# A change to a kernel

A Trainium2 kernel in Tile. Each change is traced through the code before it is run; then its result is given, and at the end why.

## The inputs

From the reference program:

~~~python
kernel_name = 'mk_gps_d4_gnn_r32_a7efb1'
~~~

The reference program's inputs, by name, type and shape:

~~~text
x: float32 [3125, 256]
src: int32 [50000]
dst: int32 [50000]
edge_attr_32: float32 [50000, 32]
edge_type_4: int32 [50000]
edge_weight: float32 [50000]
L0_gnn_self_W: float32 [256, 256]
L0_gnn_self_b: float32 [256]
L0_gnn_rel_W: float32 [4, 256, 256]
L0_mix_W_qk: float32 [2, 256, 256]
L0_mix_b_qk: float32 [2, 256]
L0_mix_W_v: float32 [256, 256]
L0_mix_b_v: float32 [256]
L0_mix_gamma: float32 [256]
L0_mix_beta: float32 [256]
L0_ffn_gate_w: float32 [256, 8]
L0_ffn_gate_b: float32 [8]
L0_ffn_w1: float32 [8, 256, 1024]
L0_ffn_b1: float32 [8, 1024]
L0_ffn_w2: float32 [8, 1024, 256]
L0_ffn_b2: float32 [8, 256]
L1_gnn_lin_W: float32 [256, 256]
L1_gnn_att_src: float32 [4, 64]
L1_gnn_att_dst: float32 [4, 64]
L1_gnn_lin_edge_W: float32 [256, 32]
L1_gnn_att_edge: float32 [4, 64]
L1_gnn_bias: float32 [256]
L1_mix_kln_weight: float32 [8, 1, 32]
L1_mix_kln_bias: float32 [8, 1, 32]
L1_mix_vln_weight: float32 [8, 1, 32]
L1_mix_vln_bias: float32 [8, 1, 32]
L1_ffn_Wr: float32 [256, 8]
L1_ffn_br: float32 [8]
L1_ffn_W1: float32 [8, 256, 512]
L1_ffn_b1: float32 [8, 512]
L1_ffn_W2: float32 [8, 512, 256]
L1_ffn_b2: float32 [8, 256]
L1_ffn_gamma: float32 [256]
L1_ffn_beta: float32 [256]
L2_gnn_W: float32 [256, 256]
L2_gnn_bias: float32 [256]
L2_gnn_gamma: float32 [256]
L2_gnn_beta: float32 [256]
L2_mix_t: float32 [4]
L2_mix_w_qkv: float32 [256, 384]
L2_mix_mem_kv: float32 [2, 4, 32, 4]
L2_mix_w_out: float32 [128, 256]
L2_mix_b_out: float32 [256]
L2_mix_g_out: float32 [256]
L2_mix_g_pre: float32 [256]
L2_ffn_router_w1: float32 [256, 128]
L2_ffn_router_b1: float32 [128]
L2_ffn_router_w2: float32 [128, 6]
L2_ffn_router_b2: float32 [6]
L2_ffn_expert_w1: float32 [6, 256, 256]
L2_ffn_expert_b1: float32 [6, 256]
L2_ffn_expert_w2: float32 [6, 256, 256]
L2_ffn_expert_b2: float32 [6, 256]
L2_ffn_expert_w3: float32 [6, 256, 256]
L2_ffn_expert_b3: float32 [6, 256]
L3_gnn_W_l: float32 [256, 256]
L3_gnn_b_l: float32 [256]
L3_gnn_W_r: float32 [256, 256]
L3_gnn_gamma: float32 [256]
L3_gnn_beta: float32 [256]
L3_mix_ln1_g: float32 [256]
L3_mix_ln1_b: float32 [256]
L3_mix_Wx: float32 [256, 256]
L3_mix_bx: float32 [256]
L3_mix_Wq: float32 [32, 4]
L3_mix_Wk: float32 [32, 4]
L3_mix_Wv: float32 [32, 32]
L3_mix_Wo: float32 [256, 256]
L3_mix_bo: float32 [256]
L3_mix_ln2_g: float32 [256]
L3_mix_ln2_b: float32 [256]
L3_mix_W1: float32 [256, 1024]
L3_mix_b1: float32 [1024]
L3_mix_W2: float32 [1024, 256]
L3_mix_b2: float32 [256]
L3_ffn_W_gat: float32 [256, 16]
L3_ffn_att_src: float32 [4, 4]
L3_ffn_att_dst: float32 [4, 4]
L3_ffn_b_gat: float32 [16]
L3_ffn_ln_gamma: float32 [16]
L3_ffn_ln_beta: float32 [16]
L3_ffn_W1: float32 [4, 256, 512]
L3_ffn_b1: float32 [4, 512]
L3_ffn_W2: float32 [4, 512, 256]
L3_ffn_b2: float32 [4, 256]
L3_ffn_edge_index: int32 [2, 32768]
~~~

## The kernel

This version passes the check below. Parts that the changes do not touch are left out, as marked.

~~~python
import numpy as np
import concourse.bass as bass
import concourse.tile as tile
from concourse import mybir
from concourse.masks import make_identity
F32 = mybir.dt.float32
BF16 = mybir.dt.bfloat16
F32R = mybir.dt.float32r
I32 = mybir.dt.int32
AF = mybir.ActivationFunctionType
OP = mybir.AluOpType
AX = mybir.AxisListType
PSUM = bass.MemoryType.PSUM
ENGINES = [e for e in mybir.EngineType if e != mybir.EngineType.Unassigned]
DRAM = bass.MemoryType.DRAM
P = 128
N = 3125
T = 25
NP = T * P
TAIL = N - (T - 1) * P
D = 256
E1 = 50000
C1 = -(-E1 // P)
E2 = 32768
C2 = E2 // P
EG = 98
# ... lines 27 to 31 left out
GROUPS = [(t, min(4, T - t)) for t in range(0, T, 4)]
CAP = 489
AHEAD = 12
HALO = 40
CB = 16
# ... lines 37 to 39 left out
NX = 6
# ... lines 41 to 45 left out
def near(c, nt=T):
    return range(max(0, (c - 3) >> 4), min(nt - 1, (c + 3) >> 4) + 1)
def window(c, nt=T):
    ts = near(c, nt)
# ... lines 50 to 52 left out
def chain(*gens):
    for g in gens:
        for v in g:
            yield v
def drive(*gens):
    live = list(gens)
    while live:
        for g in list(live):
            for _ in range(g[1]):
                try:
                    next(g[0])
                except StopIteration:
                    live.remove(g)
                    break
def beside(main, *others):
    for i, _ in enumerate(main):
# ... lines 69 to 71 left out
def bcast_rows(ap, n, parts=P):
# ... lines 73 to 75 left out
class Net:
# ... lines 77 to 80 left out
        self.one_hots = 8
        self.pump = self.product = self.px = None
        self.wide = False
    def ps(self, n=512, name="mm", parts=P):
        return self.psum.tile([P, 512], F32, name=name)[:parts, :n]
# ... lines 86 to 91 left out
        last = len(pairs) - 1
# ... lines 93 to 97 left out
    def evac(self, out, in_):
        self.flip ^= 1
        if self.flip:
            self.nc.scalar.copy(out, in_)
        else:
            self.nc.vector.tensor_copy(out, in_)
    def load(self, pool, name, ap, shape=None, dtype=F32, tag=None):
        t = pool.tile(list(shape or ap.shape), dtype, name=tag or name)
        self.nc.sync.dma_start(t, ap)
        return t
# ... lines 108 to 128 left out
    def ln_rows(self, pool, src, dst, name, n=T):
# ... lines 130 to 133 left out
    def transpose_group(self, src, dst, t0, n, copy=None):
# ... lines 135 to 140 left out
    def norm_rows(self, t0, n, act=False):
# ... lines 142 to 157 left out
    def turn(self, t0, n, act=False):
        self.transpose_group(lambda t: self.xn[:, t, :], self.xnT, t0, n, self.nc.scalar.copy if act else None)
    def norm_tiles(self, t0, n, act=False):
# ... lines 161 to 176 left out
        for t0, n in GROUPS:
            self.norm_tiles(t0, n)
    def norm_after(self, *done, then=None):
        for t0, n in GROUPS:
# ... lines 181 to 188 left out
    def col_max(self, pool, src, f, name, extra=None):
# ... lines 190 to 213 left out
        nc.vector.tensor_reduce(mx, s, axis=AX.X, op=OP.max)
        nc.vector.tensor_tensor(oh, s, mx[:, :, None].to_broadcast(full), op=OP.is_lt)
        nc.vector.scalar_tensor_tensor(oh, oh, float(e), iota, op0=OP.mult, op1=OP.add)
        nc.vector.tensor_reduce(ix, oh, axis=AX.X, op=OP.min)
# ... lines 218 to 221 left out
        iota = self.iota_e(pool, n, e, name)
# ... lines 223 to 237 left out
        self.nc.gpsimd.iota(i, pattern=[[0, n], [1, e]], base=0, channel_multiplier=0)
# ... lines 239 to 244 left out
        nc.vector.tensor_reduce(m, s, axis=AX.X, op=OP.max)
        nc.vector.tensor_sub(s, s, b)
        nc.scalar.activation(s, s, AF.Exp)
        nc.vector.tensor_reduce(m, s, axis=AX.X, op=OP.add)
# ... lines 249 to 252 left out
    def routing(self, pool, s, e, name):
        nc = self.nc
        full = [P, T, e]
        o1, o2, w1, w2, _, _ = self.top2(pool, s, T, e, name)
# ... lines 257 to 261 left out
    def block_mask(self, pool, name, parts, cols, pw, cw, c0=0):
# ... lines 263 to 267 left out
        base = pw * (c0 // cw)
        nc.gpsimd.affine_select(v, v, pattern=[[-pw, b], [0, cw]], base=-base, channel_multiplier=1,
                                compare_op=OP.is_ge, fill=0.0)
        nc.gpsimd.affine_select(v, v, pattern=[[pw, b], [0, cw]], base=base + pw - 1, channel_multiplier=-1,
                                compare_op=OP.is_ge, fill=0.0)
# ... lines 273 to 286 left out
    def edge_rank(self, g, pool, deg=None):
# ... lines 288 to 290 left out
        if deg is not None:
            lo = pool.tile([P, n], I32, name="lo")
# ... lines 293 to 295 left out
            nc.vector.tensor_scalar(lo, g["dst"], 127, None, op0=OP.bitwise_and)
            nc.vector.tensor_scalar(hi, g["dst"], 7, None, op0=OP.logical_shift_right)
            nc.vector.tensor_copy(lof, lo)
            nc.vector.tensor_copy(hif, hi)
            pd = self.ps(T, name="acc")
# ... lines 301 to 321 left out
    def scatter(self, table, idx, src, op=None):
        kw = {} if op is None else {"compute_op": op}
# ... lines 324 to 332 left out
    def after_all(self, key, reader):
        info = mybir.DependencyInfo(mybir.DependencyClass.Sync, mybir.DependencyReason.DATA)
        for n in self.apart[key]:
            self.tc.add_manual_dep(reader.ins, n, info, reason="reads what they write")
    def zero_tables(self, name, n=NT):
        ts = []
# ... lines 339 to 344 left out
    def seg_sum(self, pool, g, table, gidx, weight, ts):
        nc = self.nc
        n = g["n"]
        G, S = {}, {}
        for i in range(n + LAG + 1):
            if i < n:
                G[i] = self.gather(pool, "G", table, gidx[:, i:i + 1], D, LAG + 3)
            c = i - LAG
            if 0 <= c < n:
                p = self.dst_row(g, c)
                e = pool.tile([P, P], F32, name="E", bufs=3)
                if weight is None:
                    nc.vector.tensor_scalar(e, p, g["dstf"][:, c:c + 1], None, op0=OP.is_equal)
                else:
                    nc.vector.tensor_scalar(e, p, g["dstf"][:, c:c + 1], weight[:, c:c + 1],
                                            op0=OP.is_equal, op1=OP.mult)
                pm = self.ps(D, name="g")
                nc.tensor.matmul(pm, e, G.pop(c), start=True, stop=True)
                S[c] = pool.tile([P, D], F32, name="S", bufs=NT + 2)
                nc.scalar.copy(S[c], pm)
            c -= 1
# ... lines 366 to 390 stand in the diff
        t = k // 2
        pair = rows_c.dtype == F32R
        if self.px is None:
            e = pool.tile([P, P], rows_c.dtype, name="E", bufs=self.one_hots)
            nc.vector.tensor_scalar(e, self.iota_row, g["dl"][:, c:c + 1], None, op0=OP.is_equal)
        else:
            if c % 4 == 0:
                m = min(4, g["n"] - c)
                A["hot"] = pool.tile([P, 4, P], F32, name="E4", bufs=self.one_hots)
                nc.vector.tensor_tensor(A["hot"][:, :m], self.io(P)[:, None, :].to_broadcast([P, m, P]),
                                        g["dl"][:, c:c + m, None].to_broadcast([P, m, P]), op=OP.is_equal)
            e = A["hot"][:, c % 4]
        if c == 0 or window(c - 1, nt) != k:
            A["sum"] = self.ps(2 * w if pair else w, name="seg")
        last = c == g["n"] - 1 or window(c + 1, nt) != k
        self.product = nc.tensor.matmul(A["sum"], e, rows_c, start=(c == 0 or window(c - 1, nt) != k), stop=last).ins
        if not last:
            return
        acc = A.pop("sum")
        def take(out, a):
            nc.scalar.copy(out, a[:, :w])
            if pair:
                nc.vector.tensor_add(out, out, a[:, w:])
        if k % 2 == 0:
            A["own"] = pool.tile([P, w], F32, name="W_own", bufs=2)
            take(A["own"], acc)
        else:
            if t == 0:
                A["side"] = pool.tile([P, w], F32, name="W_side", bufs=2)
                nc.vector.memset(A["side"][:64], 0.0)
            side, A["side"] = A["side"], pool.tile([P, w], F32, name="W_side", bufs=2)
            take(side[64:], acc[:64])
            take(A["side"][:64], acc[64:])
            own = A.pop("own")
            nc.vector.tensor_add(own, own, side)
            close(t, own)
        if k == 2 * (nt - 1):
# ... lines 428 to 438 stand in the diff
                nc.vector.memset(r[:, D:], 1.0)
        A = {}
        for i in range(n + ahead):
            if i < n:
                nc.gpsimd.indirect_dma_start(out=ring[i % len(ring)][:, :wide], out_offset=None, in_=table,
# ... lines 444 to 454 stand in the diff
        for i, t in enumerate(ts):
            v = t.rearrange("(t p) f -> p t f", p=P)[:, t0:t0 + n, :]
            if i == 0:
                nc.sync.dma_start(out, v)
# ... lines 459 to 462 left out
    def gat_tables(self, name, pool, proj, ss, sd, d):
# ... lines 464 to 466 left out
        src_t = self.dram.tile([NP, wp], F32, name=name + "src")
# ... lines 468 to 472 left out
        first = pool.tile([P, T, w], F32, name="first")
# ... lines 474 to 481 left out
        ts = []
# ... lines 483 to 487 left out
    def gat(self, pool, g, tables, d, eatt=None):
        nc = self.nc
        src_t, ts = tables
# ... lines 491 to 494 left out
        G, CUR, ATT, E, PEN, PA, MC, PM, S = ({} for _ in range(9))
# ... lines 496 to 505 left out
            e = E[c] = pool.tile([P, P], F32, name="E", bufs=3)
# ... lines 507 to 524 left out
            new = S[c] = pool.tile([P, wa + 8], F32, name="S", bufs=4)
# ... lines 526 to 580 left out
    def lin(self, t, off, dims):
        return bass.AP(tensor=t.tensor, offset=t.offset + off, ap=dims)
    def counts(self, pool, key, n, nk, base):
        nc = self.nc
        m = 512 // nk
        io = self.iota2[:, None, :nk].to_broadcast([P, m, nk])
        p = self.ps(m * nk)
        for c0 in range(0, n, m):
            w = min(m, n - c0)
            oh = pool.tile([P, m, nk], BF16, name="ct_oh", bufs=2)
            if w < m:
                nc.vector.memset(oh, 0.0)
            nc.vector.tensor_tensor(oh[:, :w], io[:, :w], key[:, c0:c0 + w, None].to_broadcast([P, w, nk]),
                                    op=OP.is_equal)
            nc.tensor.matmul(p, self.ones16, oh.rearrange("p c k -> p (c k)"), start=(c0 == 0), stop=(c0 + m >= n))
        tot = pool.tile([P, nk], F32, name="ct_t")
        one = pool.tile([P, nk], F32, name="ct_1")
        nc.vector.tensor_reduce(tot, p.rearrange("p (c k) -> p k c", k=nk), axis=AX.X, op=OP.add)
        nc.vector.memset(one, 1.0)
        nc.vector.memset(base[:, 0:1], 0.0)
        nc.vector.tensor_tensor_scan(base[:, 1:], one[:, 1:], tot[:, :nk - 1], 0.0, OP.mult, OP.add)
    def sort_places(self, pool, key, n, nk, base, place, span):
# ... lines 603 to 609 left out
        one = pool.tile([P, span], BF16, name="so_one")
# ... lines 611 to 618 left out
        for s0 in range(0, n, span):
# ... lines 620 to 630 left out
            nc.vector.tensor_scalar(bl, bi, 255, None, op0=OP.bitwise_and)
            nc.vector.tensor_copy(top[32:33], bl[32:33])
            nc.vector.tensor_sub(top[:1], cur[:1], bl[:1])
            for c0 in range(0, sn, m):
                w = min(m, sn - c0)
                flat = lambda v: v[:, c0:c0 + w].rearrange("p c k -> p (c k)")
                p = self.ps(w * nk)
                nc.tensor.matmul(p, self.ones16, flat(cum), start=True, stop=False)
                nc.tensor.matmul(p.rearrange("p (c k) -> p c k", k=nk), self.ones16,
                                 top[:, None, :].to_broadcast([P, w, nk]), start=False, stop=False)
                nc.tensor.matmul(p, self.triu16, flat(oh), start=False, stop=True)
                sel = pool.tile([P, m, nk], F32, name="so_sel", bufs=2)
                nc.vector.tensor_tensor(sel[:, :w], p.rearrange("p (c k) -> p c k", k=nk), oh[:, c0:c0 + w], op=OP.mult)
                nc.vector.tensor_reduce(pos[:, s0 + c0:s0 + c0 + w], sel[:, :w], axis=AX.X, op=OP.add)
                yield
            if s0 + span < n:
                p = self.ps(nk)
# ... lines 648 to 657 stand in the diff
        if lo is None:
            lo = pool.tile([P, n], F32, name="so_lo")
        nc.vector.tensor_copy(place, pos)
        nc.vector.tensor_scalar(ti, place, 127, None, op0=OP.bitwise_and)
        nc.vector.tensor_copy(lo, ti)
        nc.vector.tensor_scalar(ti, place, 7, None, op0=OP.logical_shift_right)
        nc.vector.tensor_copy(pos, ti)
        nc.vector.scalar_tensor_tensor(place, lo, float(n), pos, op0=OP.mult, op1=OP.add)
    def send(self, table, place, rec, n):
        for c in range(n):
            yield self.scatter_apart(table.name, table, place[:, c:c + 1], rec[:, c, :])
    def some(self, gen, n):
        for _ in range(n):
            yield next(gen)
    def load_all(self, pool, name, table, cols):
        v = table.rearrange("(p c) f -> p (c f)", p=P)
        t = pool.tile(list(v.shape), F32, name=name)
# ... lines 675 to 691 stand in the diff
        nc.tensor.matmul(p, self.triu, deg, start=True, stop=True)
        q = self.ps(n)
        nc.tensor.matmul(q, self.ones, deg, start=True, stop=True)
        tot = pool.tile([P, n], F32, name="st_tot")
        pre = pool.tile([P, n], F32, name="st_pre")
        nc.vector.tensor_copy(tot, q)
        nc.vector.memset(pre[:, 0:1], float(first))
# ... lines 699 to 702 left out
    def first_edges(self, idx, deg):
        with self.tc.tile_pool(name="fe", bufs=1) as pool:
            pre = self.starts(pool, deg, T, HALO)
# ... lines 706 to 708 left out
    def breaks(self, pool, dlin, n, bufs=2):
        nc = self.nc
        nb, per = -(-n // CB), -(-n // 4)
# ... lines 712 to 717 left out
        with self.tc.tile_pool(name="br", bufs=1) as tmp:
# ... lines 719 to 727 left out
        with self.tc.tile_pool(name="brc", bufs=1) as tmp:
# ... lines 729 to 736 left out
        per = penc.shape[0]
        sh = pool.tile([per, 4, w, 4], F32, name="sh")
        self.after_all(seed.name, nc.sync.dma_start(sh, self.lin(seed, 0, [[P * 4, per], [per * P * 4, 4], [1, w * 4]])))
        ps = [self.ps(4 * per) for _ in range(4)]
# ... lines 741 to 749 left out
    def gat_near(self, pool, g, table, pre, pen, d, close, size, wait):
# ... lines 751 to 754 left out
        ring = pool.tile([P, size, 4, f], F32, name="ring")
# ... lines 756 to 764 left out
        info = mybir.DependencyInfo(mybir.DependencyClass.Sync, mybir.DependencyReason.DATA)
        def batch(b):
            c0 = b * CB
            lo, hi = (c0 + 1 if b else 0), min(c0 + CB + 1, n)
            for s, e, r in spans(lo, hi):
                v = nc.vector.tensor_add(att[:, s + 1:e + 1, :], r[:, :, :, d + 1], pre[:, s:e, :])
                self.tc.add_manual_dep(v.ins, self.product.name, info, reason="not ahead of its gathers")
# ... lines 772 to 806 left out
        A = {}
        live = []
        for i in range(n + late):
# ... lines 810 to 821 left out
            if c >= 0:
                r = ring[:, c % size]
                if c % 4 == 0:
# ... lines 825 to 828 left out
                    if pair:
                        parts = pool.tile([P, 4, 8 * f], F32R, name="parts", bufs=2)
# ... lines 831 to 834 left out
    def gat_close(self, pool, table, d, aself, nodeg, eps, out):
# ... lines 836 to 838 left out
        def close(t, acc):
            pr = pool.tile([P, 4, f], F32, name="self", bufs=2)
            nc.sync.dma_start(pr.rearrange("p h f -> p (h f)"), table[t * P:(t + 1) * P, :])
            s = acc.rearrange("p (h f) -> p h f", h=4)
            m = pool.tile([P, 4], F32, name="c_m", bufs=2)
            ab = pool.tile([P, 2, 4], F32, name="c_ab", bufs=2)
            nc.vector.tensor_scalar(ab[:, 0, :], s[:, :, d + 1], nodeg[:, t:t + 1], None, op0=OP.add)
            nc.vector.tensor_max(m, ab[:, 0, :], aself[:, t, :])
            nc.vector.tensor_sub(ab[:, 0, :], ab[:, 0, :], m)
            nc.vector.tensor_sub(ab[:, 1, :], aself[:, t, :], m)
            nc.scalar.activation(ab, ab, AF.Exp)
            o = pool.tile(full, F32, name="c_o", bufs=2)
            nc.vector.tensor_mul(o, s[:, :, :d + 1], ab[:, 0, :, None].to_broadcast(full))
            v = pr[:, :, :d + 1]
            nc.vector.tensor_mul(v, v, ab[:, 1, :, None].to_broadcast(full))
            nc.vector.tensor_add(o, o, v)
            rd = pool.tile([P, 4, 1], F32, name="c_r", bufs=2)
            nc.vector.tensor_scalar(rd, o[:, :, d:], eps, None, op0=OP.add)
            nc.vector.reciprocal(rd, rd)
            nc.vector.tensor_mul(o[:, :, :d], o[:, :, :d], rd.to_broadcast([P, 4, d]))
            out(t, o[:, :, :d])
# ... lines 860 to 879 left out
    def bn_relu_add(self, pool, h, gamma, beta):
        nc = self.nc
        full = [P, T, D]
        p = self.ps(D, name="acc")
# ... lines 884 to 886 left out
        nc.scalar.activation(mean, p, AF.Copy, scale=1.0 / N)
        nc.vector.tensor_sub(h, h, mean[:, None, :].to_broadcast(full))
        p = self.ps(D, name="acc")
# ... lines 890 to 900 left out
    def bn_start(self, pool):
        nc = self.nc
        b = {"pool": pool}
        b["m"] = pool.tile([32, D], F32, name="bn_m")
        b["h"] = self.dram.tile([NP, D], F32, name="bn_h")
        b["n"] = pool.tile([32, 1], F32, name="bn_n")
        nc.gpsimd.memset(b["n"], float(P))
        nc.gpsimd.affine_select(b["n"], b["n"], pattern=[[0, 1]], base=T - 2, channel_multiplier=-1,
# ... lines 909 to 914 stand in the diff
        p = self.ps(D)
        nc.tensor.matmul(p, self.ones[:r, :], h[:r], start=True, stop=True)
        m = pool.tile([1, D], F32, name="bn_r", bufs=2)
        nc.scalar.activation(m, p[:1], AF.Copy, scale=1.0 / r)
        nc.sync.dma_start(b["m"][t:t + 1, :], m)
# ... lines 920 to 925 stand in the diff
    def bn_end(self, b, pool, gamma, beta):
        nc, tmp = self.nc, pool
        w = b["n"][:T].to_broadcast([T, P])
        p = self.ps(D)
        nc.tensor.matmul(p, w, b["m"][:T], start=True, stop=True)
        mean = tmp.tile([P, D], F32, name="bn_mean")
        nc.scalar.activation(mean, p, AF.Copy, scale=1.0 / N)
        d = tmp.tile([T, D], F32, name="bn_dm")
# ... lines 934 to 946 left out
    def bn_rows(self, b, order=GROUPS):
        for t0, n in order:
# ... lines 949 to 952 left out
        for t0, n in order:
# ... lines 954 to 981 left out
        for t0 in range(0, T, 5):
# ... lines 983 to 992 left out
    def l0_close(self, pool, closed):
# ... lines 994 to 996 left out
        def close(t, acc):
            deg, rd = self.deg[:, t:t + 1], self.rdeg[:, t:t + 1]
            nc.scalar.copy(deg, acc[:, D:])
            nc.vector.tensor_scalar(rd, deg, 1.0, None, op0=OP.max)
            nc.vector.reciprocal(rd, rd)
            s = pool.tile([P, D], F32, name="cs", bufs=2)
            nc.vector.scalar_tensor_tensor(s, acc[:, :D], rd, b, op0=OP.mult, op1=OP.add)
            p = self.ps(D)
            self.mm(p, [(self.tok(t, k), w[:, k, :]) for k in range(2)])
            nc.vector.tensor_add(s, s, p)
            nc.vector.scalar_tensor_tensor(self.x[:, t, :], s, 0.0, self.x[:, t, :], op0=OP.max, op1=OP.add)
            closed.add(t)
        return close
    def l0_mix(self, pool):
# ... lines 1011 to 1020 left out
        key = pool.tile([P, T, D], F32, name="key")
# ... lines 1022 to 1036 left out
            p = self.ps(D + 1, name="acc")
# ... lines 1038 to 1080 left out
    def l0_ffn(self, pool, lean=False, pr=None):
        nc, a = self.nc, self.a
        NE, FF = 8, 1024
# ... lines 1084 to 1095 left out
        iota = self.iota_e(pool, T, NE, "l0r")
        oh, prob, idx = self.first_max(pool, pr, full, iota, "l0r")
        ohf = oh.rearrange("p t e -> p (t e)")
        before = self.ps(T * NE)
        nc.tensor.matmul(before, self.triu, ohf, start=True, stop=True)
# ... lines 1101 to 1115 left out
        nc.vector.tensor_reduce(pos, pre, axis=AX.X, op=OP.add)
        kept = pool.tile([P, T], F32, name="kept")
        nc.vector.tensor_scalar(kept, pos, float(CAP), None, op0=OP.is_lt)
# ... lines 1119 to 1123 left out
        nc.vector.scalar_tensor_tensor(wi, idx, float(CAP), slot, op0=OP.mult, op1=OP.add)
        nc.vector.tensor_scalar(slot, pos, float(CAP - 1), None, op0=OP.min)
        nc.vector.scalar_tensor_tensor(ri, idx, float(CAP), slot, op0=OP.mult, op1=OP.add)
# ... lines 1127 to 1172 left out
        nc.vector.tensor_reduce(fin, inf, axis=AX.X, op=OP.add)
# ... lines 1174 to 1282 left out
        table = self.dram.tile([NP, D + 8], F32, name="l1rows")
# ... lines 1284 to 1322 left out
        mask = self.m32
        both = self.ps(2 * P, name="acc")
        kv = [both[:, :P], both[:, P:]]
        nc.tensor.matmul(both, self.zeros[:, :P], self.zeros, start=True, stop=False)
        for t0 in range(0, T, 5):
# ... lines 1328 to 1375 left out
        for t0 in range(0, T, 5):
# ... lines 1377 to 1389 left out
        mask = self.m32
# ... lines 1391 to 1402 left out
        kv = [self.ps(P, name="acc"), self.ps(P, name="acc")]
# ... lines 1404 to 1429 left out
    def l1_ffn(self, pool, after=None, part=None):
        nc, a = self.nc, self.a
        NE, FF = 8, 512
# ... lines 1433 to 1440 left out
        nc.vector.tensor_reduce(mean, part, axis=AX.X, op=OP.add)
# ... lines 1442 to 1448 left out
        nc.vector.tensor_scalar(sc, rw, float(N), float(CAP), op0=OP.mult, op1=OP.max)
        nc.vector.reciprocal(sc, sc)
        nc.vector.tensor_scalar(sc, sc, float(CAP), None, op0=OP.mult)
# ... lines 1452 to 1526 left out
        for t0 in range(0, T, 5):
# ... lines 1528 to 1533 left out
        gp = self.load(pool, "gpre", a["L2_mix_g_pre"])
# ... lines 1535 to 1541 left out
        mask = self.m32
# ... lines 1543 to 1551 left out
        key = pool.tile([P, T, P], F32, name="key")
# ... lines 1553 to 1560 left out
        nc.vector.tensor_reduce(mcol, mk, axis=AX.X, op=OP.max)
# ... lines 1562 to 1571 left out
        pc = self.ps(P, name="acc")
        psm = self.ps(1, name="acc")
# ... lines 1574 to 1589 left out
        for t0 in range(0, T, 4):
# ... lines 1591 to 1618 left out
    def l2_ffn(self, pool, after=None):
        nc, a = self.nc, self.a
        NE = 6
# ... lines 1622 to 1690 left out
        iota = self.iota_e(pool, 4, NX, "l2d")
# ... lines 1692 to 1694 left out
        place = pool.tile([P, 2, T], I32, name="d_place")
        run = pool.tile([P, NX], F32, name="d_run")
# ... lines 1697 to 1756 left out
        self.tc.declare_no_dep(d.ins, group=key, reason="distinct rows")
# ... lines 1758 to 1760 left out
        return self.nc.values_load(v, engines=engines, min_val=0, max_val=top,
                                   skip_runtime_bounds_check_because="made from counts that bound it")
    def l2_slots(self, pool, d):
        nc, a = self.nc, self.a
        run, S = d["run"], SLOTS
# ... lines 1766 to 1768 left out
        one = pool.tile([P, NX], F32, name="s_one")
# ... lines 1770 to 1777 left out
        nc.vector.tensor_scalar(ni, run, 255.0, None, op0=OP.add)
# ... lines 1779 to 1788 left out
        tmp = pool.tile(full, F32, name="s_tmp")
# ... lines 1790 to 1795 left out
        nc.vector.tensor_reduce(used, oh, axis=AX.X, op=OP.add)
        nc.vector.tensor_mul(tmp, oh, co[:, None, :].to_broadcast(full))
        nc.vector.tensor_reduce(rowf, tmp, axis=AX.X, op=OP.add)
        nc.vector.scalar_tensor_tensor(used, self.iota2[:, :S], 256.0, used, op0=OP.mult, op1=OP.mult)
        nc.vector.tensor_add(rowf, rowf, used)
        first = pool.tile([P, S], I32, name="s_first")
        nc.vector.tensor_scalar(first, rowf, float(NIL), None, op0=OP.add)
        nc.vector.tensor_mul(tmp, oh, eio.to_broadcast(full))
        nc.vector.tensor_reduce(rowf, tmp, axis=AX.X, op=OP.add)
# ... lines 1805 to 1821 left out
        d.update(first=first, exp=exp, bias=bias, ri=ri)
# ... lines 1823 to 1829 left out
        def fetch(s):
            at = self.number(d["first"][0:1, s:s + 1], SP, NIL)
            of = self.number(d["exp"][0:1, s:s + 1], SP, (NX - 1) * 256)
            xb = pool.tile([P, 2, D], F32, name="xb", bufs=3)
            i = nc.sync.dma_start(xb, d["buf"][bass.ds(at, 256), :].rearrange("(k p) f -> p k f", p=P))
            self.after_all(d["buf"].name, i)
            state[s] = dict(xb=xb, of=of)
# ... lines 1837 to 1881 left out
        for t0, n in GROUPS:
# ... lines 1883 to 1897 left out
        for t0 in range(0, T, 5):
# ... lines 1899 to 1913 left out
        def close(t, acc):
            h = pool.tile([P, D], F32, name="c_h", bufs=3)
            s = pool.tile([P, 1], F32, name="c_s", bufs=2)
            nc.sync.dma_start(h, own[t * P:(t + 1) * P, :])
            nc.vector.scalar_tensor_tensor(h, acc, self.rdeg[:, t:t + 1], h, op0=OP.mult, op1=OP.add)
            j = pool.tile([P, D], F32, name="c_j")
            nc.scalar.activation(j, h, AF.Square, accum_out=s)
            nc.scalar.activation(s, s, AF.Sqrt)
            nc.vector.tensor_scalar(s, s, 1e-12, None, op0=OP.max)
            nc.vector.reciprocal(s, s)
            nc.vector.tensor_scalar(h, h, s, None, op0=OP.mult)
            self.bn_tile(bn, t, h)
        return close
    def l3_mix(self, pool, hT=None):
        nc, a = self.nc, self.a
        FF = 1024
# ... lines 1930 to 1951 left out
        with self.tc.tile_pool(name="att3", bufs=1) as pool_a:
# ... lines 1953 to 1965 left out
            key = pool_a.tile([P, T, 32], F32, name="key")
# ... lines 1967 to 1988 left out
            pk = self.ps(D, name="acc", parts=32)
            psm = self.ps(1, name="acc", parts=32)
# ... lines 1991 to 2029 left out
        with self.tc.tile_pool(name="mlp3", bufs=1) as pool_m:
# ... lines 2031 to 2066 left out
    def l3_ffn_end(self, pool, ts):
        nc, a = self.nc, self.a
        NE, FF = 4, 512
# ... lines 2070 to 2115 left out
        rec = pool.tile([P, C2, 2], F32, name="rec4")
# ... lines 2117 to 2126 left out
    def route_counts(self, dram):
        nc = self.nc
        G = 4
# ... lines 2130 to 2208 left out
    def route_places(self, pool, place, ok):
        nc = self.nc
        G = 4
# ... lines 2212 to 2424 left out
    def l3_near_ffn(self, pool, r, ready):
        nc, a = self.nc, self.a
        NE, FF = 4, 512
# ... lines 2428 to 2486 left out
    def tail_regular(self, bn, gb):
        nc, tc, a = self.nc, self.tc, self.a
        tp = lambda name: tc.tile_pool(name=name, bufs=1)
        with tp("ffn3") as fp, tp("g3") as gp, Banks(self, mm=4, ga=2, seg=2):
# ... lines 2491 to 2510 left out
            with tp("set4") as p:
                rows_d, aself, gin, pre, fill, end = self.l3_near_setup(gp, p)
# ... lines 2513 to 2520 left out
            close = self.gat_close(gp, rows_d, 4, aself, nodeg, 1e-16, out)
# ... lines 2522 to 2555 left out
    def destinations(self, pool):
        self.g["dst"] = self.load(pool, "e1dst", self.a["dst"], dtype=I32)
        self.g["dstf"] = pool.tile([P, C1], F32, name="e1dstf")
        self.nc.vector.tensor_copy(self.g["dstf"], self.g["dst"])
    def bits(self, pool, nodes, name, shift, mask=None):
        n = nodes.shape[1]
        i = pool.tile([P, n], I32, name=name + "_i")
        f = pool.tile([P, n], F32, name=name)
        if mask is None:
            self.nc.vector.tensor_scalar(i, nodes, shift, None, op0=OP.logical_shift_right)
        else:
            self.nc.vector.tensor_scalar(i, nodes, mask, None, op0=OP.bitwise_and)
        self.nc.vector.tensor_copy(f, i)
        return f
    def sixteenths(self, pool, name, base, n=C1):
        i = pool.tile([P, n], I32, name=name + "_i")
        f = pool.tile([P, n], F32, name=name)
        self.nc.gpsimd.iota(i, pattern=[[1, n]], base=base, channel_multiplier=0)
# ... lines 2574 to 2584 stand in the diff
        self.nc.vector.tensor_scalar(a, a, 1.0, 1.0, op0=OP.max, op1=OP.subtract)
        self.nc.vector.scalar_tensor_tensor(a, b, float(nt - 1), a, op0=OP.min, op1=OP.add)
        self.nc.vector.tensor_scalar(a, a, 64.0, None, op0=OP.mult)
        return a
    def outside(self, dl, junk, bad):
        for k, (lim, op) in enumerate(((-0.5, OP.is_lt), (P - 0.5, OP.is_gt))):
            self.nc.vector.tensor_scalar(junk, dl, lim, None, op0=op)
            self.nc.vector.tensor_reduce(bad[:, k:k + 1], junk, axis=AX.X, op=OP.add)
    def ordered(self, pool, dstf, n, dlin, bad):
        nc = self.nc
        per = -(-n // 4)
        dc = pool.tile([per, 4, P], F32, name="od_dc")
        edge = pool.tile([1, lin_size(n) - n * P], F32, name="od_e")
        nc.vector.memset(edge[:, :HALO], -1.0)
        nc.vector.memset(edge[:, HALO:], 8000.0)
        nc.sync.dma_start(dlin[:, :HALO], edge[:, :HALO])
        nc.sync.dma_start(dlin[:, HALO + n * P:], edge[:, HALO:])
        p = self.ps(4 * P, parts=per)
        for q in range(4):
            m = min(per, n - per * q)
            nc.tensor.transpose(p[:m, q * P:(q + 1) * P], dstf[:, q * per:q * per + m], self.ident)
            self.evac(dc[:m, q, :], p[:m, q * P:(q + 1) * P])
            nc.sync.dma_start(self.lin(dlin, HALO + q * per * P, [[P, m], [1, P]]), dc[:m, q, :])
        dh = pool.tile([per, 4, P + HALO], F32, name="od_dh")
        nc.sync.dma_start(dh, self.lin(dlin, 0, [[P, per], [per * P, 4], [1, P + HALO]]))
        jk = pool.tile([per, 4, P], F32, name="od_jk")
        mine = dh[:, :, HALO:]
        def compare():
            nc.vector.scalar_tensor_tensor(jk, mine, 0.0, dh[:, :, HALO - 1:P + HALO - 1], op0=OP.add,
                                           op1=OP.is_lt, accum_out=bad[:per, 0:1])
            nc.vector.tensor_tensor(jk, mine, dh[:, :, :P], op=OP.is_equal)
# ... lines 2616 to 2629 stand in the diff
        nc.tensor.matmul(p, self.ones, bad, start=True, stop=True)
        tot = pool.tile([P, 1], F32, name="nb_s")
        nc.vector.tensor_reduce(tot, p, axis=AX.X, op=OP.add)
        nc.vector.tensor_scalar(ok, tot, 0.5, None, op0=OP.is_lt)
    def value(self, ok):
        return self.nc.values_load(ok[0:1, 0:1], engines=ENGINES, min_val=0, max_val=1,
                                   skip_runtime_bounds_check_because="a comparison gives 0 or 1")
    def regular(self, pool, g):
# ... lines 2638 to 2653 stand in the diff
    def fast(self):
        nc, tc, a = self.nc, self.tc, self.a
        g = self.g
        with tc.tile_pool(name="keepf", bufs=1) as keep, tc.tile_pool(name="dramf", bufs=1, space=DRAM) as dram:
            self.dram = dram
            tp = lambda name: tc.tile_pool(name=name, bufs=1)
            plain = dict(mm=6, acc=2)
            edges = dict(mm=3, acc=2, g=3)
            sums = dict(mm=3, acc=1, seg=2, cnt=1, px=1)
            self.deg2 = keep.tile([P, T], F32, name="deg2")
            ok4 = keep.tile([P, 1], I32, name="ok4")
            self.unfit = keep.tile([P, 4], F32, name="unfit")
            pr0, gate0 = self.l0_gate(keep)
# ... lines 2667 to 2673 stand in the diff
                self.numbers()
                self.one_hots = 3
# ... lines 2676 to 2693 stand in the diff
                    self.pump = Pump(tc, send, 700)
                    beside(self.l0_ffn(p, True, pr0), (self.route_scans(sp), 1, 3))
            with tp("att1") as gp:
                closed, self.mixed = set(), set()
                pre = gp.tile([P, 4 * EG, 4], F32, name="pre")
                nodeg = gp.tile([P, T], F32, name="nodeg")
                nc.vector.tensor_scalar(nodeg, self.deg, 0.5, -BIG, op0=OP.is_lt, op1=OP.mult)
                pen, penc = self.breaks(gp, self.dlin, C1)
                part, add_part = self.part_sums(keep)
                with Banks(self, **plain), tp("set1") as p:
                    table, aself, vb = self.l1_near_setup(gp, p, pre, penc)
# ... lines 2705 to 2708 left out
                with Banks(self, mm=2, acc=1, ga=2, seg=2, px=1), tp("mix1") as mp:
                    self.numbers()
                    self.one_hots = 2
                    close = self.gat_close(gp, table, 64, aself, nodeg, 1e-12, add_x)
# ... lines 2713 to 2717 left out
            with Banks(self, **plain):
                route = tp("route")
                rec4, place4 = self.route_lists(route.__enter__())
                by_dst = dram.tile([P * C2, 2], F32, name="by_dst")
                nc.sync.dma_start(by_dst.rearrange("(p c) f -> p (c f)", p=P).rearrange("p (k f) -> p k f", k=2),
                                  self.zeros[:, None, :].to_broadcast([P, 2, D]))
                self.dlin2 = dram.tile([1, lin_size(C2)], F32, name="dlin2")
                send4 = self.send(by_dst, place4, rec4, C2)
                with tp("set2") as sp, tp("low") as lp, tp("ffn1") as p:
                    tab, fill2 = self.linear_table("tab2", sp, self.load(sp, "w", wtile(a["L2_gnn_W"])))
                    after1, rest1 = self.norm_behind(fill2)
                    self.pump = Pump(tc, send, 560)
# ... lines 2730 to 2733 left out
                    for _ in low:
                        pass
                for _ in send:
                    pass
            self.one_hots = 8
            norms = dict(mm=3, acc=2, seg=2, bn=1)
# ... lines 2740 to 2754 stand in the diff
                    self.bn_rows(bn)
                    d2, dispatch = self.l2_dispatch(p)
                    for _ in self.some(send4, 44):
                        pass
                    self.bn_apply(bn, sc, sh, dispatch)
                with Banks(self, **plain):
                    self.l2_slots(p, d2)
                    with tp("set3") as sp:
                        tab, fill3 = self.linear_table("tab3", sp, self.load(sp, "wl", wtile(a["L3_gnn_W_lT"])),
                                                        pair=True)
                        own, fill_own = self.linear_table("self3", sp, self.load(sp, "wr", wtile(a["L3_gnn_W_rT"])),
                                                          self.rowb(sp, "L3_gnn_b_l"))
# ... lines 2767 to 2769 left out
                        with tp("exp2") as xp:
                            for _ in self.l2_sparse(xp, d2):
                                pass
# ... lines 2773 to 2783 left out
            with tp("bn3") as bp:
                gb = [self.rowb(bp, "L3_gnn_" + k) for k in ("gamma", "beta")]
                bn = self.bn_start(bp)
# ... lines 2787 to 2801 left out
    def general(self):
        nc, tc, a = self.nc, self.tc, self.a
        g = self.g
        with tc.tile_pool(name="keepg", bufs=1) as keep, tc.tile_pool(name="dramg", bufs=1, space=DRAM) as dram:
            self.dram = dram
            wgt = self.load(keep, "wgt", a["weight"])
# ... lines 2808 to 2847 left out
            with Banks(self, **edges):
                self.norm_x()
                with tp("gl2") as gp:
                    gr = self.edges(gp, a["dst"], a["src"], C1, "e3")
                    gr["idx"] = gp.tile([P, C1], I32, name="e3idx")
                    with tp("set2") as p:
                        tab, fill = self.linear_table("tab2", p, self.load(p, "w", wtile(a["L2_gnn_W"])))
# ... lines 2855 to 2864 left out
            with Banks(self, **edges):
                self.norm_x()
                with tp("set3") as p:
                    tab, fill = self.linear_table("tab3", p, self.load(p, "w", wtile(a["L3_gnn_W_lT"])))
# ... lines 2869 to 2875 left out
    def build(self):
        nc, tc, a = self.nc, self.tc, self.a
        with tc.tile_pool(name="keep", bufs=1) as keep, tc.tile_pool(name="dramk", bufs=1, space=DRAM) as dramk:
# ... lines 2879 to 2942 left out
class Pump:
# ... lines 2944 to 2946 left out
    def after(self, product, n):
        self.seen += n
        self.total += n
        if self.seen >= self.columns:
# ... lines 2951 to 2954 left out
            elif i is not None:
                info = mybir.DependencyInfo(mybir.DependencyClass.Sync, mybir.DependencyReason.DATA)
                self.tc.add_manual_dep(i, product.name, info, reason="in time with the products")
# ... lines 2958 to 2969 left out
    def tile(self, shape, dtype, name):
        return self.pool.tile(shape, dtype, name=name, bufs=self.bufs[name])
# ... lines 2972 to 3030 left out
~~~

## The check

Each version is built for the chip and then run in the instruction-level simulator with its race detector on. The run must end, and the outputs must be finite and agree with the reference within bounds. A version can fail by a data race, a semaphore race, a deadlock, NaN or inf, wrong values, a read of memory that it has not written, or a refusal by the build. The simulator fills memory that was never written with NaN and refuses most reads of bytes that still belong to an earlier tile. Tile gives a tile its slot at its first write; tiles of one tag take their slots in the order in which the code first writes them, while other ready work may be reordered; a deadlock over slots is found when the kernel is built.

## Change 1, to the kernel above

~~~diff
--- before.py
+++ after.py
@@ -366,25 +366,6 @@
             if c >= 0:
                 self.scatter(ts[c % NT], g["idx"][:, c:c + 1], S.pop(c), OP.add)
             yield
-    def one_hot(self, pool, g, c, weight=None):
-        ts = near(c, g["tiles"])
-        w = len(ts) * P
-        e = pool.tile([P, 2 * P], F32, name="E", bufs=self.one_hots)
-        if weight is None:
-            self.nc.vector.tensor_scalar(e[:, :w], self.iota2[:, :w], g["dl"][:, c:c + 1], None, op0=OP.is_equal)
-        else:
-            self.nc.vector.tensor_scalar(e[:, :w], self.iota2[:, :w], g["dl"][:, c:c + 1], weight[:, c:c + 1],
-                                         op0=OP.is_equal, op1=OP.mult)
-        return [(t, e[:, j * P:(j + 1) * P]) for j, t in enumerate(ts)]
-    def to_tiles(self, pool, g, c, rows_c, A, w, close, weight=None):
-        for t, e in self.one_hot(pool, g, c, weight):
-            first = c == 0 or t not in near(c - 1, g["tiles"])
-            last = c == g["n"] - 1 or t not in near(c + 1, g["tiles"])
-            if first:
-                A[t] = self.ps(w, name="seg")
-            self.nc.tensor.matmul(A[t], e, rows_c, start=first, stop=last)
-            if last:
-                close(t, A.pop(t))
     def to_windows(self, pool, g, c, rows_c, A, w, close):
         nc, nt = self.nc, g["tiles"]
         k = window(c, nt)
@@ -428,11 +409,11 @@
             own = A.pop("own")
             nc.vector.tensor_add(own[:64], own[:64], A.pop("side")[:64])
             close(t, own)
-    def seg_near(self, pool, g, table, gidx, close, count=False, ahead=AHEAD, weight=None):
+    def seg_near(self, pool, g, table, gidx, close, count=False, ahead=AHEAD):
         nc = self.nc
         n = g["n"]
         w = D + count
-        wide = D if weight is not None or count else table.shape[1]
+        wide = D if count else table.shape[1]
         ring = [pool.tile([P, max(w, wide)], F32, name=f"G{i}") for i in range(ahead + 4)]
         if count:
             for r in ring:
@@ -444,11 +425,8 @@
                                              in_offset=bass.IndirectOffsetOnAxis(ap=gidx[:, i:i + 1], axis=0))
             c = i - ahead
             if c >= 0:
-                if weight is None:
-                    r = ring[c % len(ring)]
-                    self.to_windows(pool, g, c, r if wide == D else r.bitcast(F32R), A, w, close)
-                else:
-                    self.to_tiles(pool, g, c, ring[c % len(ring)], A, w, close, weight)
+                r = ring[c % len(ring)]
+                self.to_windows(pool, g, c, r if wide == D else r.bitcast(F32R), A, w, close)
             yield
     def table_sum(self, pool, ts, t0, n, out):
         nc = self.nc
@@ -648,10 +626,74 @@
                 nc.tensor.matmul(p, self.ones16, cum[:, sn, :], start=True, stop=True)
                 nc.vector.tensor_add(cur, cur, p)
         self.rows_of(pool, pos, n, place, key)
-    def source_places(self, place):
-        with self.tc.tile_pool(name="sort0", bufs=1) as pool:
-            skey = self.bits(pool, self.g["src"], "skey", 7)
-            yield from self.sort_places(pool, skey, C1, T, self.sbase, place, 40)
+    def cells(self, dram, table, place, value):
+        nc, g = self.nc, self.g
+        size = C1 * P + 2 * HALO
+        lines = [dram.tile([1, size], F32, name=f"cell_{k}") for k in "kw"]
+        with self.tc.tile_pool(name="cell_a", bufs=1) as pool:
+            src = [pool.tile([P, C1], F32, name="cl_k"), self.load(pool, "cl_w", self.a["weight"])]
+            nc.vector.scalar_tensor_tensor(src[0], self.load(pool, "cl_d", self.a["dst"], dtype=I32), 4096.0, g["src"],
+                                           op0=OP.mult, op1=OP.add)
+            edge = pool.tile([1, 3 * HALO], F32, name="cl_e")
+            for k, v in enumerate((-1.0, -2.0, 0.0)):
+                nc.vector.memset(edge[:, k * HALO:(k + 1) * HALO], v)
+            for ln, (a, b) in zip(lines, ((0, 1), (2, 2))):
+                nc.sync.dma_start(ln[:, :HALO], edge[:, a * HALO:(a + 1) * HALO])
+                nc.sync.dma_start(ln[:, size - HALO:], edge[:, b * HALO:(b + 1) * HALO])
+            yield
+            for s, ln in zip(src, lines):
+                for q in range(4):
+                    m = min(EG, C1 - EG * q)
+                    p = self.ps(P, parts=EG)
+                    nc.tensor.transpose(p[:m], s[:, q * EG:q * EG + m], self.ident)
+                    dc = pool.tile([EG, P], F32, name="cl_c", bufs=2)
+                    self.evac(dc[:m], p[:m])
+                    nc.sync.dma_start(self.lin(ln, HALO + q * EG * P, [[P, m], [1, P]]), dc[:m])
+                    yield
+        v = table[:NP * NP].rearrange("(p f) o -> p (f o)", p=100)
+        z = self.zeros[:100, None, :].to_broadcast([100, 20, D])
+        info = mybir.DependencyInfo(mybir.DependencyClass.Sync, mybir.DependencyReason.DATA)
+        def clear(i):
+            if i < 20:
+                d = nc.sync.dma_start(v[:, i * 20 * D:(i + 1) * 20 * D].rearrange("p (k d) -> p k d", d=D), z)
+                self.tc.add_manual_dep(d.ins, self.product.name, info, reason="in time with the products")
+        with self.tc.tile_pool(name="cell_b", bufs=1) as pool:
+            key = pool.tile([P, C1 + 2 * HALO], F32, name="cl_key")
+            w = pool.tile([P, C1 + HALO], F32, name="cl_wl")
+            later = pool.tile([P, C1], F32, name="cl_l")
+            nc.sync.dma_start(key, self.lin(lines[0], 0, [[C1, P], [1, C1 + 2 * HALO]]))
+            nc.sync.dma_start(w, self.lin(lines[1], HALO, [[C1, P], [1, C1 + HALO]]))
+            nc.vector.memset(later, 0.0)
+            yield
+            nc.vector.tensor_copy(value, w[:, :C1])
+            for s in range(1, HALO):
+                eq = pool.tile([P, C1 + HALO], F32, name="cl_eq", bufs=2)
+                mine = pool.tile([P, C1], F32, name="cl_m", bufs=2)
+                nc.vector.tensor_tensor(eq[:, :C1 + s], key[:, HALO - s:HALO + C1], key[:, HALO:HALO + C1 + s],
+                                        op=OP.is_equal)
+                nc.vector.tensor_mul(mine, eq[:, s:s + C1], w[:, s:s + C1])
+                yield
+                nc.vector.tensor_max(later, later, eq[:, :C1])
+                nc.vector.tensor_add(value, value, mine)
+                if s % 2:
+                    clear(s // 2)
+                yield
+            ki = pool.tile([P, C1], I32, name="cl_ki")
+            nc.vector.tensor_copy(ki, key[:, HALO:HALO + C1])
+            first = True
+            for shift, mask, pitch in ((0, 127, 1), (7, 31, P * NP), (12, 127, NP), (19, 31, P)):
+                b = pool.tile([P, C1], I32, name="cl_b", bufs=2)
+                nc.vector.tensor_scalar(b, ki, shift, mask, op0=OP.logical_shift_right, op1=OP.bitwise_and)
+                if first:
+                    nc.vector.tensor_copy(place, b)
+                else:
+                    nc.vector.scalar_tensor_tensor(place, b, float(pitch), place, op0=OP.mult, op1=OP.add)
+                first = False
+                yield
+            aside = pool.tile([P, C1], I32, name="cl_b", bufs=2)
+            nc.gpsimd.iota(aside, pattern=[[1, C1]], base=NP * NP, channel_multiplier=C1)
+            nc.vector.tensor_mul(later, later, aside)
+            nc.vector.tensor_max(place, place, later)
     def rows_of(self, pool, pos, n, place, lo=None):
         nc = self.nc
         ti = pool.tile([P, n], I32, name="so_ti")
@@ -675,17 +717,36 @@
         d = self.nc.sync.dma_start(t, v)
         self.after_all(table.name, d)
         return t.rearrange("p (c f) -> p c f", f=cols)
-    def by_source(self, pool, table):
-        nc = self.nc
-        v = self.load_all(pool, "rec2", table, 3)
-        g = {"n": C1, "tiles": T}
-        g["src"] = pool.tile([P, C1], I32, name="e3src")
-        g["dl"] = pool.tile([P, C1], F32, name="e3dl")
-        nc.vector.tensor_copy(g["src"], v[:, :, 0])
-        with self.tc.tile_pool(name="bs", bufs=1) as tmp:
-            lo = self.first_nodes(tmp, self.sixteenths(tmp, "bs", 13))
-            nc.vector.tensor_sub(g["dl"], v[:, :, 1], lo)
-        return g, v[:, :, 2]
+    def dense_sum(self, pool, rows_d, cells, close):
+        nc = self.nc
+        h = pool.tile([P, T, D], F32, name="H")
+        for t0, n in GROUPS:
+            nc.sync.dma_start(h[:, t0:t0 + n, :],
+                              rows_d[t0 * P:(t0 + n) * P, :].rearrange("(t p) f -> p t f", p=P))
+        v = cells[:NP * NP].rearrange("(s p f) o -> s p (f o)", p=P, f=NP)
+        blocks, closing = {}, []
+        def fetch(i):
+            t, k = divmod(i, 5)
+            if t < T:
+                b = blocks[i] = pool.tile([P, 5 * P], F32, name="cells", bufs=5)
+                self.after_all(cells.name, nc.sync.dma_start(b, v[t, :, k * 5 * P:(k + 1) * 5 * P]))
+        for i in range(4):
+            fetch(i)
+        for t in range(T):
+            acc = self.ps(D, name="seg")
+            for k in range(5):
+                fetch(5 * t + k + 4)
+                b = blocks.pop(5 * t + k)
+                for d in range(5):
+                    i = 5 * k + d
+                    nc.tensor.matmul(acc, b[:, d * P:(d + 1) * P], h[:, i, :], start=(i == 0), stop=(i == T - 1))
+                if k == 4:
+                    closing.append(close(t, acc))
+                closing = [x for x in closing if next(x, self) is not self]
+                yield
+        for x in closing:
+            for _ in x:
+                pass
     def starts(self, pool, deg, n, first=0):
         nc = self.nc
         p = self.ps(n)
@@ -909,6 +970,9 @@
                                 compare_op=OP.is_ge, fill=float(TAIL))
         return b
     def bn_tile(self, b, t, h):
+        for _ in self.bn_steps(b, t, h):
+            pass
+    def bn_steps(self, b, t, h):
         nc, pool = self.nc, b["pool"]
         r = rows(t)
         nc.sync.dma_start(b["h"][t * P:(t + 1) * P, :], h)
@@ -920,6 +984,7 @@
         d = pool.tile([P, D], F32, name="bn_d", bufs=2)
         nc.vector.scalar_tensor_tensor(d, p, -1.0 / r, h, op0=OP.mult, op1=OP.add)
         nc.scalar.activation(d, d, AF.Square)
+        yield
         if t == 0:
             b["sq"] = self.ps(D, name="bn")
         nc.tensor.matmul(b["sq"], self.ones[:r, :], d[:r], start=(t == 0), stop=(t == T - 1))
@@ -2574,11 +2639,6 @@
         self.nc.vector.tensor_scalar(i, i, 4, None, op0=OP.logical_shift_right)
         self.nc.vector.tensor_copy(f, i)
         return f
-    def first_nodes(self, pool, lim):
-        v = pool.tile([P, lim.shape[1]], F32, name="lo128")
-        self.nc.vector.tensor_scalar(lim, lim, 1.0, 1.0, op0=OP.max, op1=OP.subtract)
-        self.nc.vector.tensor_scalar(v, lim, 128.0, None, op0=OP.mult)
-        return v
     def windows(self, pool, name, n, nt):
         a = self.sixteenths(pool, name + "_wa", 13, n)
         b = self.sixteenths(pool, name + "_wb", 3, n)
@@ -2616,14 +2676,6 @@
             nc.vector.scalar_tensor_tensor(jk, mine, float(N), jk, op0=OP.is_lt, op1=OP.mult,
                                            accum_out=bad[:per, 1:2])
         return compare
-    def uneven(self, pool, base, nk, bad):
-        nc = self.nc
-        even = pool.tile([P, nk], F32, name="ue")
-        nc.vector.tensor_scalar(even, self.iota2[:, :nk], -2048.0, None, op0=OP.mult)
-        nc.vector.tensor_add(even, even, base)
-        nc.vector.tensor_mul(even, even, even)
-        nc.vector.tensor_scalar(even, even, 384.0 * 384.0, None, op0=OP.is_gt)
-        nc.vector.tensor_reduce(bad, even, axis=AX.X, op=OP.add)
     def none_bad(self, pool, bad, ok):
         nc = self.nc
         p = self.ps(bad.shape[1])
@@ -2638,16 +2690,13 @@
         nc = self.nc
         full = [P, C1]
         junk = pool.tile(full, F32, name="rg_j")
-        bad = pool.tile([P, 5], F32, name="rg_b")
+        bad = pool.tile([P, 4], F32, name="rg_b")
         nc.vector.memset(bad, 0.0)
         g["dl"] = self.keep.tile(full, F32, name="e1dl")
         nc.vector.tensor_sub(g["dl"], g["dstf"], self.windows(pool, "rg", C1, T))
         self.outside(g["dl"], junk, bad[:, 0:2])
         self.dlin = self.dramk.tile([1, lin_size(C1)], F32, name="dlin")
         self.ordered(pool, g["dstf"], C1, self.dlin, bad[:, 2:4])()
-        self.sbase = self.keep.tile([P, T], F32, name="sbase")
-        self.counts(pool, self.bits(pool, g["src"], "rg_k", 7), C1, T, self.sbase)
-        self.uneven(pool, self.sbase, T, bad[:, 4:5])
         ok = pool.tile([P, 1], I32, name="rg_ok")
         self.none_bad(pool, bad, ok)
         return ok
@@ -2667,7 +2716,8 @@
             order = tp("order")
             op = order.__enter__()
             place = op.tile([P, C1], I32, name="place")
-            rec = op.tile([P, C1, 3], F32, name="rec")
+            value = op.tile([P, C1], F32, name="value")
+            cells = dram.tile([NP * NP + C1 * P, 1], F32, name="cells")
             with tp("gl0") as gp, Banks(self, **sums):
                 gi = gp.tile([P, C1], I32, name="gi")
                 closed = set()
@@ -2676,18 +2726,13 @@
                 with tp("set0") as sp:
                     ty = self.load(sp, "type", a["type"], dtype=I32)
                     nc.vector.scalar_tensor_tensor(gi, g["src"], 4.0, ty, op0=OP.mult, op1=OP.add)
-                    nc.scalar.copy(rec[:, :, 2], self.load(sp, "weight", a["weight"]))
-                    dst = self.load(sp, "dst", a["dst"], dtype=I32)
-                    nc.scalar.copy(rec[:, :, 0], dst)
-                    nc.scalar.copy(rec[:, :, 1], g["src"])
                 with tp("mix0") as mp:
                     drive((self.seg_near(gp, g, self.h_tab, gi, self.l0_close(gp, closed), True), 3),
                           (self.l0_mix(mp), 1), (self.norm_after(closed, self.mixed, then=gate0), 1),
-                          (chain(self.source_places(place), self.route_counts(dram)), 2))
+                          (chain(self.cells(dram, cells, place, value), self.route_counts(dram)), 2))
             self.px = None
             with Banks(self, **plain):
-                sorted_e = dram.tile([P * C1, 3], F32, name="by_src")
-                send = self.send(sorted_e, place, rec, C1)
+                send = self.send(cells, place, value[:, :, None], C1)
                 for _ in range(16):
                     next(send)
                 with tp("ffn0") as p, tp("scan4") as sp:
@@ -2740,15 +2785,15 @@
             with tp("bn2") as bp:
                 with Banks(self, **norms):
                     with tp("gl2") as gp:
-                        gr, wgt = self.by_source(gp, sorted_e)
                         b = self.rowb(gp, "L2_gnn_bias")
                         bn = self.bn_start(gp)
                         def close2(t, acc):
                             h = gp.tile([P, D], F32, name="c_h", bufs=3)
                             nc.vector.tensor_add(h, acc, b)
-                            self.bn_tile(bn, t, h)
+                            yield
+                            yield from self.bn_steps(bn, t, h)
                         with tp("mix2") as mp:
-                            drive((self.seg_near(gp, gr, tab, gr["src"], close2, weight=wgt), 3), (self.l2_mix(mp), 1))
+                            drive((self.dense_sum(gp, tab, cells, close2), 1), (self.l2_mix(mp), 1))
                         sc, sh = self.bn_end(bn, bp, self.rowb(gp, "L2_gnn_gamma"), self.rowb(gp, "L2_gnn_beta"))
                     ffn2 = tp("ffn2")
                     p = ffn2.__enter__()
~~~

### Trace

1. Hunks in order.
 - `one_hot` and `to_tiles` are removed, and `seg_near` loses `weight`.
 - `source_places` is replaced by `cells`: DRAM lines `cell_k` and `cell_w`, SBUF pools `cell_a` and `cell_b`, PSUM tag `mm`, and clears of `table`.
 - `by_source` is replaced by `dense_sum`: SBUF tags `H` and `cells`, PSUM tag `seg`.
 - `bn_tile` becomes a loop over the generator `bn_steps`.
 - `first_nodes`, `uneven` and `sbase` are removed, and `bad` goes from 5 columns to 4.
 - `fast` swaps `rec` for `value`, allocates a DRAM table of NP*NP + C1*P rows, and makes `close2` a generator.

2. Line layout. C1 = 391, so C1*P = 50048 and `size` = 50128. Each transpose takes `s[:, q*EG:q*EG+m]` into `p[:m]`; m is 98, 98, 98, 97, which adds to 391. The write at `HALO + q * EG * P` with `[[P, m], [1, P]]` puts edge c*128+p at 40 + c*128 + p. The last ends at 40+50048, where the tail edge of 40 begins, so every element is written. The read `[[C1, P], [1, C1 + 2 * HALO]]` ends at 127*391 + 471 = 50128, exactly `size`. The weight read starts at 40 and ends at 40 + 49657 + 431 = 50128. Both fit, and no byte is unwritten.

3. Are the line reads ordered after the line writes? The body writes and the reads go through `self.lin`, which builds an AP on `t.tensor`; the edge writes are plain slices of the same tile. The kept `ordered` writes and reads `dlin` with the same helper, and DRAM tiles are tracked by Tile through the tensor. The write and read regions overlap, so a dependency results.

4. Key exactness. The key is dst*4096+src. Since `outside` confines dst to the windows, dst is at most 3199; the key is at most about 13.1 million, below 2^24. The Trainium skill's VectorE page says integer operands are exact only below that number in the fp32 datapath, so equality and the cast to `ki` are exact.

5. Duplicate handling. For s, `eq[j]` compares position j-s with j. At s=1: key columns 39:431 against 40:432, 392 wide, into `eq[:, :392]`; `eq[:, 1:392]` is read with `w[:, 1:392]`. At s=20: key columns 20:431 against 40:451, 411 wide. At s=39: key columns 1:431 against 40:470, 430 wide of 431; the read 39:430 is inside. Thus `value[j]` gains the weights of later equal edges, and `later[j]` marks an edge with an earlier twin. Do twins ever lie 40 or more apart? `ordered` compares `mine` with `dh[:, :, :P]`, 40 back, and rejects equality for nodes below N; with dst sorted, twins of real nodes lie within 39. Halo keys -1 and -2 equal no real key. Padding edges may chain, but each after the first has a twin within 39 if they are contiguous.

6. Places. Fields: src low, pitch 1; src tile, pitch 409600; dst low, pitch 3200; dst tile, pitch 128. The maximum is 24*409600 + 127*3200 + 24*128 + 127 = 10,239,999, the last cell. Aside values run from 10,240,000 to 10,290,047; the table has 10,290,048 rows. All remain below 2^24 and in bounds. Distinct edges get distinct rows, as the skill's DMA page demands of one scatter's indices. `b` and `aside` share the two slots of `cl_b`: five writes, each previous value consumed before reuse, so no slot cycle.

7. Clears. `clear(s // 2)` for odd s gives 0 to 19, each 100 rows by 5120; 20*5120 = 102400 = 10,240,000/100. The whole matrix is zeroed. Could `self.product` still be None at the first clear? Calls into `cells`: 1, then 8, then 1, then one in s=1; the clear runs in call 12, which is round 6 at two per round. `seg_near` at three per round reaches i=12 in round 5 and sets `self.product`. It is set.

8. Are scatters after the clears? `by_dst` is cleared by a tracked DMA and filled by the same `send`; `scatter_apart`'s body is left out, but `declare_no_dep` is printed for a group of "distinct rows", and the clears are not issued through it. Tile's tracking of writes to `cells` therefore orders clear and scatter. The sources `place` and `value` are complete, because `drive` exhausts the generators before `send` is created.

9. Reads of the matrix. `fetch` passes its DMA to `after_all(cells.name, …)`, the key that `send` uses through `table.name`. Every scatter is traced by then: `for _ in send: pass` stands before the bn2 block. Asides are never fetched, since `v` uses `cells[:NP*NP]`.

10. Product orientation. `v[t]` has rows of dst low and columns of dst tile*128 + src low. Block i is `b[:, d*P:(d+1)*P]`, with K = dst low and M = src low; `h[:, i, :]` holds dst tile i. The sum for source tile t is right: the old code also gathered by dst (`rec` column 0) and closed by src (column 1).

11. Zero times NaN? H now reads rows 3125 to 3199 too. Are they written? `linear_table`'s body is left out. The same helper makes `self3`, and L3's `close` reads `own[t * P:(t + 1) * P, :]` in full for t=24, so at least that use fills whole tiles. Finite values there rest on hidden tail rows of x; `gat_close` likewise reads whole tiles. Nothing printed gives NaN.

12. Slots of `cells`. Prologue fetches 0 to 3; trip 0 fetches 4 and pops 0; trip 1 fetches 5 into slot 0, whose five products precede it. Trip 60 (t=12, k=0) fetches 64 into block 59's slot. Trip 124 asks for 128, where t=25 stops it. Five slots suffice.

13. Closers. At k=4 the generator is appended and stepped at once: `h = acc + b` frees `seg`, which has two banks. The next trip runs `bn_steps` to the Square; the one after does the `sq` product and ends, dropped by `next(x, self) is not self`. For t=24 the final loop drains it, so `stop` is issued. `mm` tile `p` is read before the yield; `bn_d` has two slots and one live. Order in `sq` stays t=0 to 24. Banks are 3+2+2+1 = 8.

14. L3's `close` calls `bn_tile`, which drains the generator. Column 4 of `bad` has no remaining printed user. Other callers of removed helpers, if any, are in left-out lines.

15. Space. H takes 25,600 bytes and `cells` 12,800. Gone are the ring, 16,384; `E`, 8,192; and about 7,820 for `rec2`, `e3src` and `e3dl`. With `rec` replaced by `value` in the still open `order` pool, growth is about 3 KB, and the total in that phase cannot be formed. Cell pools hold about 16 KB at most, against the dropped `sort0`, two loads and 3 KB of `rec`.

16. Weighing. No printed line gives a fault. The riskiest new access is the fetch of scattered cells, closed by `self.after_all(cells.name, …)` after `send` is drained. Left over are SBUF room in the L2 phase and the padded table rows. The forecast is that it passes.

Verdict before the run: it passes the check (chance of passing: 79 in 100).

### Result

The version passed the check. It also gave the right result on a Trainium2 chip.

## Why change 1 passed

A near version failed with a data race:

~~~text
RaceCondition: Single-core race (core 0)
WRITE(cells_642) without proper synchronization with prior op WRITE(cells_642) that updates DMASW2_49 to 3952, but this WRITE only waited on DMASW2_49 >= 3936. Both are SDMA packets (numbered per (queue, engine) ring, over the whole run, in the order their producers registered them): prior is packet #394 on SWDGE queue 0 (qPoolDynamic) engine 14; current is packet #395 on SWDGE queue 0 (qPoolDynamic) engine 0: different SDMA engines of one queue, and nothing but a waited semaphore orders packets across engines. Remedy: wait the earlier DMA's semaphore before issuing the later one, or keep ever [cut]
[cut]
~~~

From that version to this one:

~~~diff
--- before.py
+++ after.py
@@ -691,5 +691,8 @@
                 first = False
                 yield
-            nc.vector.scalar_tensor_tensor(place, later, float(NP * NP), place, op0=OP.mult, op1=OP.max)
+            aside = pool.tile([P, C1], I32, name="cl_b", bufs=2)
+            nc.gpsimd.iota(aside, pattern=[[1, C1]], base=NP * NP, channel_multiplier=C1)
+            nc.vector.tensor_mul(later, later, aside)
+            nc.vector.tensor_max(place, place, later)
     def rows_of(self, pool, pos, n, place, lo=None):
         nc = self.nc
@@ -2715,5 +2718,5 @@
             place = op.tile([P, C1], I32, name="place")
             value = op.tile([P, C1], F32, name="value")
-            cells = dram.tile([NP * NP + P, 1], F32, name="cells")
+            cells = dram.tile([NP * NP + C1 * P, 1], F32, name="cells")
             with tp("gl0") as gp, Banks(self, **sums):
                 gi = gp.tile([P, C1], I32, name="gi")
~~~

The easiest place to break is the rows that repeated edges are sent to. A twin that `later` marks must leave its matrix cell to the first edge; here it still writes, to a row aside. `base=NP * NP, channel_multiplier=C1` with `[[1, C1]]` gives 10,240,000 + 391p + c, a different row for every edge up to 10,290,047. The table has `NP * NP + C1 * P` = 10,290,048 rows. The products stay below 2^24, so they are exact.

The near version's `float(NP * NP)` with `op1=OP.max` sent every marked twin to the one row 10,240,000. Its message shows two writes to `cells`: the earlier raises DMASW2_49 to 3952, while the later waited only for 3936. Both are on the SWDGE queue, while the printed clears go through `nc.sync`, and the remedy speaks of an earlier and a later DMA, so these are two scatters. That each carries a twin fits the diff, which changes only the rows given to marked twins and the size of the table. The printed `declare_no_dep` gives "distinct rows" as its reason. The body of `scatter_apart` is left out, but if that line covers its scatters, the shared row made the reason untrue. The message states the rule: only a waited semaphore orders packets across engines. The DMA page agrees that nothing orders DMAs across the 16 engines.

The trace in hindsight. The forecast was right. Step 6 decided it: the aside rows run from 10,240,000 to 10,290,047, distinct and inside the table. It cites the DMA page for one scatter only; the near message concerns two DMAs, and the distinct rows cover both cases.

Step 8 rested on the left-out body of `scatter_apart`, step 11 on that of `linear_table`, and step 15 on a total that cannot be formed. Step 5's padding edges and step 14's other callers were also left open. The pass settles room, build and, for the inputs run, order and finite values. The chip result is reported separately as right. Inputs with more padding or repeats are not run.

To carry over. When scatters into one table are declared free of dependencies because their rows are distinct, check that the rows for discarded or repeated entries that are written to the table are also distinct, within a scatter and across all of them, and that the table has room for them.
